# A change to a kernel

A Trainium2 kernel in raw Bass. Each change is traced through the code before it is run; then its result is given, and at the end why.

## The inputs

From the reference program:

~~~python
kernel_name = 'mk_macaron_d1_jaxref_r8_8e3625'
~~~

The reference program's inputs, by name, type and shape:

~~~text
L0_attn_hidden_states: float32 [8, 256, 128]
L0_attn_Wq: float32 [128, 128]
L0_attn_Wk: float32 [128, 128]
L0_attn_Wv: float32 [128, 128]
L0_attn_Wg: float32 [128, 128]
L0_attn_Wo: float32 [128, 128]
L0_attn_lepe_w: float32 [128, 1, 5]
L0_attn_lepe_b: float32 [128]
L0_ffn_Wr: float32 [128, 8]
L0_ffn_br: float32 [8]
L0_ffn_W1: float32 [8, 128, 512]
L0_ffn_b1: float32 [8, 512]
L0_ffn_W2: float32 [8, 512, 128]
L0_ffn_b2: float32 [8, 128]
~~~

## The kernel

This version passes the check below. Parts that the changes do not touch are left out, as marked.

~~~python
from contextlib import ExitStack
import numpy as np
import concourse.bass as bass
from concourse import mybir
P = 128
D = 128
TOKENS, SEQ = 2048, 256
HEADS, DK = 8, 16
EXPERTS, HIDDEN = 8, 512
HC = HIDDEN // P
GROUPS = 2
GT = TOKENS // GROUPS // P
# ... lines 13 to 19 left out
HALF = 512
TAPS = 5
EPS = 1e-5
WSCALE = 64.0
WCOLS = 4 * HIDDEN
# ... lines 25 to 29 left out
C_ID, C_MASK, C_COST, C_SINT = 0, 128, 256, 512
# ... lines 31 to 55 left out
def program(nc, x_in, wr_in, br_in, w1_in, b1_in, w2_in, b2_in, wattn_in, lepe_in, cf_in, ch_in, out):
    with ExitStack() as ctx:
        def sb(name, shape, dt=F32):
            return ctx.enter_context(nc.sbuf_tensor(name, shape, dt))
        def sem(name):
            return ctx.enter_context(nc.semaphore(name))
        sorted_x = nc.dram_tensor("sorted_x", [SLOTS, 2 * D], F16, kind="Internal").ap()
        sorted_y = nc.dram_tensor("sorted_y", [SLOTS, D], F32, kind="Internal").ap()
        bank = [ctx.enter_context(nc.psum_tensor(f"bank{i}", [P, 512], F32)) for i in range(8)]
        cf, ch = sb("cf", [P, C_END]), sb("ch", [P, 3 * P], F16)
        ident, mask = cf[:, C_ID:C_ID + P], cf[:, C_MASK:C_MASK + P]
        rank = cf[:, C_RANK:C_RANK + EXPERTS]
        ident16, before, ones16 = ch[:, 0:P], ch[:, P:2 * P], ch[:, 2 * P:3 * P]
# ... lines 69 to 71 left out
        lepe = sb("lepe", [P, TAPS + 1])
        w1f, w2f = sb("w1f", [P, EXPERTS, HIDDEN]), sb("w2f", [P, EXPERTS, HIDDEN])
        bf, bres = sb("bf", [P, HC + 1, P]), sb("bres", [P, HC + 1, P])
        bhi, bias = sb("bhi", [P, HC + 1, P], BF16), sb("bias", [P, HC + 1, P], BF16)
        table = sb("table", [P, EXPERTS, WCOLS], F16)
# ... lines 77 to 88 left out
        cnt, tiles = sb("cnt", [P, EXPERTS], I32), sb("tiles", [P, EXPERTS], I32)
        cum, first = sb("cum", [P, EXPERTS]), sb("first", [P, EXPERTS])
# ... lines 91 to 98 left out
        act = sb("act", [P, RING, HIDDEN])
        acth, actl = sb("acth", [P, RING, HIDDEN], F16), sb("actl", [P, RING, HIDDEN], F16)
        ybuf = sb("ybuf", [P, TURN, D])
        yback = [sb(f"yback{g}", [P, GT, D]) for g in range(GROUPS)]
        t1, t2, t3, t4 = (sb(f"t{i}", [P, HALF]) for i in range(4))
        qr, kr = sb("qr", [P, 2, HALF]), sb("kr", [P, HALF])
# ... lines 105 to 115 stand in the diff
        w2_loaded = [sem(f"w2_loaded{h}") for h in range(2)]
        bias_zeroed, bias_loaded = sem("bias_zeroed"), sem("bias_loaded")
# ... lines 118 to 124 stand in the diff
        onehot_ready, ranks_ready = sem("onehot_ready"), sem("ranks_ready")
        pos_ready, expert_ready, xs_ready = sem("pos_ready"), sem("expert_ready"), sem("xs_ready")
        isrow_ready = sem("isrow_ready")
        sorted_done = [sem(f"sorted_done{g}") for g in range(GROUPS)]
        back_done = [[sem(f"back_done{g}_{t}") for t in range(GT)] for g in range(GROUPS)]
        w_landed = [sem(f"w_landed{s}") for s in range(TURN)]
        x_landed = [sem(f"x_landed{q}") for q in range(2)]
        y_stored = [sem(f"y_stored{q}") for q in range(2)]
        tile_turned, tileT_ready = sem("tile_turned"), sem("tileT_ready")
        hid_ready, gelu_ready = sem("hid_ready"), sem("gelu_ready")
        acth_ready, actl_ready = sem("acth_ready"), sem("actl_ready")
        y_ready, y_copied = sem("y_ready"), sem("y_copied")
        q_ready, v_ready, gate_ready, k_ready, vrow_ready = (
            sem(n) for n in ("q_ready", "v_ready", "gate_ready", "k_ready", "vrow_ready"))
# ... lines 139 to 146 stand in the diff
        HE = [slice(h * EXPERTS // 2, (h + 1) * EXPERTS // 2) for h in range(2)]
        NORM = {(0, 0): 0, (0, 1): 1, ("a", 0): 2, ("a", 1): 3, (1, 0): 4, (1, 1): 5}
        ROUTED = {1: 1, 2: 2, 3: 2, 4: 2, 5: 3}
# ... lines 150 to 157 left out
        def _(sp):
            def load_rows(g):
                sp.dma_start(x[:, g * GT:(g + 1) * GT, :],
                             x_in[g * GT * P:(g + 1) * GT * P, :].rearrange("(t p) d -> p t d", p=P)
                             ).then_inc(x_in_sem[g], 16)
            def clear_slots(g):
                own = slice(g * GTILES * P, (g + 1) * GTILES * P)
                sp.dma_start(sorted_x[own, :].rearrange("(n p) d -> p n d", p=P),
                             zeros[:, None, :].to_broadcast([P, GTILES, 2 * D])).then_inc(slots_cleared[g], 16)
            load_rows(0)
            sp.dma_start(cf[:], cf_in).then_inc(consts_loaded, 16)
            sp.dma_start(ch[:], ch_in).then_inc(consts_loaded, 16)
            sp.dma_start(wr[:], wr_in).then_inc(consts_loaded, 16)
            sp.dma_start(br[:], br_in.to_broadcast([P, EXPERTS])).then_inc(consts_loaded, 16)
            for h in range(2):
                sp.dma_start(w1f[:, HE[h], :], w1_in[HE[h]].rearrange("e d h -> d e h")).then_inc(w1_loaded[h], 16)
            sp.wait_ge(zeros_set, 1)
            clear_slots(0)
            for h in range(2):
                sp.dma_start(w2f[:, HE[h], :].rearrange("p e (c d) -> p e c d", c=HC),
                             w2_in[HE[h]].rearrange("e (c p) d -> p e c d", p=P)).then_inc(w2_loaded[h], 16)
# ... lines 179 to 181 left out
            sp.dma_start(wattn[:], wattn_in).then_inc(attn_loaded, 16)
            sp.dma_start(lepe[:], lepe_in).then_inc(attn_loaded, 16)
            def load_tile_rows(f, i, q):
                if later(f, i):
                    sp.wait_ge(tile_turned, f * NT + i * TURN + (q * RING + RING - TURN))
                row = i * (TURN * P) + q * RING * P
                sp.dma_start(ringX[:, q * RING:(q + 1) * RING, :],
                             sorted_x[bass.ds(row, RING * P), :].rearrange("(t p) d -> p t d", p=P)).then_inc(x_landed[q], 16)
            def load_weights(f, i, s):
                tile = i * TURN + s
                e = sp.value_load(expert[0:1, bass.ds(tile, 1)], min_val=0, max_val=EXPERTS - 1)
                if later(f, i):
                    sp.wait_ge(y_ready, f * NT + i * TURN + (s + 1 - TURN))
                sp.dma_start(ringW[:, s, :], table[:, bass.ds(e, 1), :]).then_inc(w_landed[s], 16)
            def turn(f, i):
                for s in range(TURN):
# ... lines 198 to 205 stand in the diff
                turn(f, 0)
                turn(f, 1)
                sp.wait_ge(expert_ready, GROUPS * f + 2)
                sp.wait_ge(sorted_done[1], 16 * GT * (f + 1))
                with sp.Fori(2, TURNS) as i:
                    turn(f, i)
            for g in range(GROUPS):
                for t in range(0, GT, 2):
                    n = g * GT + t
                    sp.wait_ge(x_final, n + 2)
                    sp.dma_start(out[n * P:(n + 2) * P, :].rearrange("(t p) d -> p t d", p=P),
                                 x[:, n:n + 2, :]).then_inc(stored, 16)
            sp.wait_ge(stored, 16 * GROUPS * GT // 2)
        @block.gpsimd
        def _(pool):
            nc.gpsimd.memset(bf[:], 0.0).then_inc(bias_zeroed, 1)
            nc.gpsimd.memset(zeros[:], 0.0).then_inc(zeros_set, 1)
# ... lines 223 to 243 stand in the diff
            def rotate(a):
                pool.wait_ge(q_used, a + 1)
# ... lines 246 to 262 stand in the diff
                sc.wait_ge(stats_ready, k + 1)
                nc.scalar.activation(std[:], mv[:, :, 1], ACT.Sqrt, bias=eps[:]).then_inc(std_ready, 1)
            def norm(k, g, h):
                sc.wait_ge(xn_turned, 2 * k + h + 1)
                nc.scalar.copy(xnT[g][:, h * HALF:(h + 1) * HALF], bank[norm_bank(k, h)][:]).then_inc(xnT_ready, 1)
            def probability(f, g):
                sc.wait_ge(shifted_ready, GROUPS * f + g + 1)
                nc.scalar.activation(ex[:], ld[g][:], ACT.Exp).then_inc(exp_ready, 1)
            def turn_copy(f, i, s):
                n = f * NT + i * TURN + s
                sc.wait_ge(tile_turned, n + 1)
                if later(f, i) or s >= RING:
                    sc.wait_ge(hid_ready, n + (1 - RING))
                nc.scalar.copy(ringT[:, s % RING, :], bank[6 + s % 2][:, 0:P].bitcast(F16)).then_inc(tileT_ready, 1)
            def gelu(f, i, s):
                n = f * NT + i * TURN + s
                sc.wait_ge(hid_ready, n + 1)
                if later(f, i) or s >= RING:
                    sc.wait_ge(actl_ready, n + (1 - RING))
                nc.scalar.activation(act[:, s % RING, :], bank[s % RING][:], ACT.Gelu, scale=1.0 / WSCALE).then_inc(gelu_ready, 1)
            def y_copy(f, i, s):
                q = s // RING
                sc.wait_ge(y_ready, f * NT + i * TURN + s + 1)
                if s % RING == 0 and later(f, i):
                    sc.wait_ge(y_stored[q], f * (16 * TURNS) + i * 16)
                nc.scalar.activation(ybuf[:, s, :], bank[3 + s % 2][:, 0:D], ACT.Copy, scale=1.0 / WSCALE).then_inc(y_copied, 1)
                if s % RING == RING - 1:
                    sc.wait_ge(y_copied, f * NT + i * TURN + s + 1)
                    row = i * (TURN * P) + q * RING * P
                    sc.dma_start(sorted_y[bass.ds(row, RING * P), :].rearrange("(t p) d -> p t d", p=P),
                                 ybuf[:, q * RING:(q + 1) * RING, :]).then_inc(y_stored[q], 16)
            def step(f, i, s, first=False, last=False):
                if not last or s + 3 < TURN:
                    turn_copy(f, *ahead(i, s, 3))
                if not first or s:
# ... lines 298 to 305 stand in the diff
                    norm(NORM["a", 0], 0, s - 3)
                if last and s == 4:
                    probability(f, 1)
            def experts(f):
# ... lines 310 to 313 left out
                for s in range(TURN):
                    step(f, 0, s, first=True)
                with sc.Fori(1, TURNS - 1) as i:
# ... lines 317 to 321 left out
            def values(a):
                sc.wait_ge(v_ready, a + 1)
                if a:
                    sc.wait_ge(conv_done, a)
                for b in range(2):
# ... lines 327 to 341 stand in the diff
                sc.dma_start(bf[rows, 0:HC, :], b1_in.rearrange("e (c p) -> e c p", p=P)).then_inc(bias_loaded, 16)
# ... lines 343 to 358 stand in the diff
            for a in range(4):
                if a == 1:
                    deviations(NORM["a", 1])
                    for h in range(2):
                        norm(NORM["a", 1], 1, h)
                if a == 2:
# ... lines 365 to 371 stand in the diff
            probability(1, 0)
            experts(1)
        @block.vector
        def _(v):
            steps = [0]
            def link(ins):
                steps[0] += 1
                ins.then_inc(dve_step, 1)
                v.wait_ge(dve_step, steps[0])
            def stats(k, g):
                for t in range(GT):
                    last = nc.vector.bn_stats(bn[:, t, :], x[:, g * GT + t, :])
                link(last)
# ... lines 385 to 387 left out
            def norm(k, g, h):
                if h == 0:
                    v.wait_ge(std_ready, k + 1)
                    link(nc.vector.reciprocal(rstd[:], std[:]))
                    if k:
                        v.wait_ge(xn_turned, 2 * k)
                for t in range(4 * h, 4 * h + 4):
                    last = nc.vector.tensor_scalar(xn[:, t, :], x[:, g * GT + t, :], mv[:, t, 0:1], rstd[:, t:t + 1],
                                                   ALU.subtract, ALU.mult)
                last.then_inc(xn_ready, 1)
            def split(k, f, g):
                v.wait_ge(xn_ready, 2 * k + 2)
                link(nc.vector.tensor_copy(xs[g][:, :, 0:D], xn[:]))
                nc.vector.tensor_tensor(xs[g][:, :, D:2 * D], xn[:], xs[g][:, :, 0:D], ALU.subtract).then_inc(xs_ready, 1)
            def choose(f, g):
                n = GROUPS * f + g
                v.wait_ge(logits_ready, n + 1)
                all3 = [P, GT, EXPERTS]
                link(nc.vector.tensor_tensor(lg[:], bank[5][:, 0:GE].rearrange("p (t e) -> p t e", t=GT),
                                             br[:, None, :].to_broadcast(all3), ALU.add))
                link(nc.vector.tensor_reduce(top[:], lg[:], X, ALU.max))
                nc.vector.tensor_tensor(ld[g][:], lg[:], top[:, :, None].to_broadcast(all3), ALU.subtract).then_inc(shifted_ready, 1)
                v.wait_ge(shifted_ready, n + 1)
                link(nc.vector.scalar_tensor_tensor(out=score[:], in0=ld[g][:], scalar=0.0, in1=rank[:, None, :].to_broadcast(all3),
                                                    op0=ALU.is_ge, op1=ALU.mult))
                link(nc.vector.tensor_reduce(best[:], score[:], X, ALU.max))
                nc.vector.tensor_tensor(onehot[:], score[:], best[:, :, None].to_broadcast(all3), ALU.is_equal).then_inc(onehot_ready, 1)
            def weigh(f, g):
                v.wait_ge(exp_ready, GROUPS * f + g + 1)
                link(nc.vector.tensor_reduce(exsum[:], ex[:], X, ALU.add))
                link(nc.vector.reciprocal(exsum[:], exsum[:]))
                link(nc.vector.tensor_scalar(coef[g][:], exsum[:], 0.5, None, ALU.mult))
            def place(f, g):
                n = GROUPS * f + g
                all3 = [P, GT, EXPERTS]
                v.wait_ge(ranks_ready, n + 1)
                link(nc.vector.tensor_scalar(cnt[:], bank[5][:, 2 * GE:2 * GE + EXPERTS], float(P - 1), None, ALU.add))
                link(nc.vector.tensor_scalar(tiles[:], cnt[:], P.bit_length() - 1, None, ALU.logical_shift_right))
                link(nc.vector.tensor_tensor_scan(cum[:], ones1[:], tiles[:], 0.0, ALU.mult, ALU.add))
                link(nc.vector.tensor_tensor(first[:], cum[:], tiles[:], ALU.subtract))
                link(nc.vector.tensor_scalar(first[:], first[:], float(P), float(g * GTILES * P), ALU.mult, ALU.add))
                link(nc.vector.tensor_tensor(posw[:], bank[5][:, GE:2 * GE].rearrange("p (t e) -> p t e", t=GT),
                                             first[:, None, :].to_broadcast(all3), ALU.add))
                link(nc.vector.tensor_tensor(posw[:], posw[:], onehot[:], ALU.mult))
                link(nc.vector.tensor_reduce(posf[:], posw[:], X, ALU.add))
                nc.vector.tensor_copy(pos[g][:], posf[:]).then_inc(pos_ready, 1)
                own, tile3 = slice(g * GTILES, (g + 1) * GTILES), [P, GTILES, EXPERTS]
                link(nc.vector.tensor_tensor(over[:], cum[:, None, :].to_broadcast(tile3),
                                             cf[:, C_TILE:C_TILE + GTILES, None].to_broadcast(tile3), ALU.is_le))
                link(nc.vector.tensor_reduce(owner[:], over[:], X, ALU.add))
                nc.vector.tensor_scalar(expert[:, own], owner[:], float(EXPERTS - 1), None, ALU.min).then_inc(expert_ready, 1)
                nc.vector.tensor_scalar(isrow[:, own], owner[:], float(EXPERTS - 1), cf[:, C_PART + 2:C_PART + 3],
                                        ALU.min, ALU.is_equal).then_inc(isrow_ready, 1)
            def biases():
                v.wait_ge(bias_loaded, 16 * 6)
                link(nc.vector.tensor_scalar(bf[:], bf[:], WSCALE, None, ALU.mult))
                link(nc.vector.tensor_copy(bhi[:], bf[:]))
                link(nc.vector.scalar_tensor_tensor(out=bres[:], in0=bhi[:], scalar=cf[:, C_PART:C_PART + 1], in1=bf[:],
                                                    op0=ALU.mult, op1=ALU.add))
# ... lines 447 to 457 stand in the diff
                if later(f, i) or s >= RING:
                    v.wait_ge(y_ready, n + (1 - RING))
                nc.vector.tensor_copy(acth[:, r, :], act[:, r, :]).then_inc(acth_ready, 1)
                v.wait_ge(acth_ready, n + 1)
                nc.vector.tensor_tensor(actl[:, r, :], act[:, r, :], acth[:, r, :], ALU.subtract).then_inc(actl_ready, 1)
# ... lines 463 to 473 stand in the diff
                for s in range(TURN):
                    act_split(f, TURNS - 1, s)
                    if s < 2:
                        add_ffn(f, 0, s)
                    if f == 0 and s == 1:
                        stats(NORM["a", 0], 0)
                    if f == 0 and s in (2, 3):
                        norm(NORM["a", 0], 0, s - 2)
            def add_ffn(f, g, h):
                for t in range(4 * h, 4 * h + 4):
                    v.wait_ge(back_done[g][t], 16 * (f + 1))
                    last = nc.vector.scalar_tensor_tensor(out=x[:, g * GT + t, :], in0=yback[g][:, t, :], scalar=coef[g][:, t:t + 1],
                                                          in1=x[:, g * GT + t, :], op0=ALU.mult, op1=ALU.add)
                    if f == 1:
                        last.then_inc(x_final, 1)
                if f == 0:
                    link(last)
            seq3 = [P, 2, SEQ]
            def two(ap):
                return ap.rearrange("p (b s) -> p b s", b=2)
            def rope(products, banks, tables, used, a, done):
                if a:
                    v.wait_ge(done, a)
                for t, b, c in zip(products, banks, tables):
                    last = nc.vector.tensor_tensor(two(t[:]), two(bank[b][:]), cf[:, None, c:c + SEQ].to_broadcast(seq3), ALU.mult)
# ... lines 499 to 501 left out
                rope((t1, t2), (0, 1), (C_COST, C_SINT), q_used, a, qr_ready)
            def rope_k(a):
                v.wait_ge(k_ready, a + 1)
# ... lines 505 to 515 stand in the diff
                v.wait_ge(kv_ready, a + 1)
# ... lines 517 to 533 stand in the diff
                v.wait_ge(proj_ready, a + 1)
                rows = x[:, 4 * a:4 * a + 4, :]
                nc.vector.tensor_tensor(rows, bank[7][:].rearrange("p (t c) -> p t c", t=4), rows, ALU.add).then_inc(x_updated, 1)
            v.wait_ge(consts_loaded, 16 * 4)
            v.wait_ge(pool_set, 1)
            v.wait_ge(x_in_sem[0], 16)
            stats(0, 0)
# ... lines 541 to 554 stand in the diff
                norm(1, 1, h)
            experts(0)
            v.wait_ge(attn_loaded, 32)
            rope_q(0)
            rope_k(0)
# ... lines 560 to 570 stand in the diff
                    weigh(0, 1)
                    for h in range(2):
                        add_ffn(0, 1, h)
                    stats(NORM["a", 1], 1)
                    for h in range(2):
                        norm(NORM["a", 1], 1, h)
                if a == 1:
                    v.wait_ge(x_updated, 2)
                    stats(NORM[1, 0], 0)
# ... lines 580 to 593 stand in the diff
                add_ffn(1, 1, h)
        @block.tensor
        def _(pe):
            def norm(k, g, h):
                pe.wait_ge(xn_ready, 2 * k + h + 1)
                if k:
                    pe.wait_ge(xnT_ready, 2 * k + h)
                    if h == 0:
                        pe.wait_ge(pos_ready, ROUTED[k])
                for t in range(4):
                    last = nc.tensor.transpose(bank[norm_bank(k, h)][:, t * P:(t + 1) * P], xn[:, 4 * h + t, :], ident)
                last.then_inc(xn_turned, 1)
            def logits(k, f, g):
                pe.wait_ge(xnT_ready, 2 * k + 2)
                for t in range(GT):
                    last = nc.tensor.matmul(bank[5][:, t * EXPERTS:(t + 1) * EXPERTS], xnT[g][:, t * P:(t + 1) * P], wr[:],
                                            start=True, stop=True)
                last.then_inc(logits_ready, 1)
            def ranks(f, g):
                pe.wait_ge(onehot_ready, GROUPS * f + g + 1)
                hot = onehot[:].rearrange("p t e -> p (t e)")
                nc.tensor.matmul(bank[5][:, GE:2 * GE], before, hot, start=True, stop=False, skip_group_check=True)
                for d in range(1, GT):
                    nc.tensor.matmul(bank[5][:, GE + d * EXPERTS:2 * GE], ones16, hot[:, 0:GE - d * EXPERTS], start=False, stop=False,
                                     skip_group_check=True)
                for t in range(GT):
                    last = nc.tensor.matmul(bank[5][:, 2 * GE:2 * GE + EXPERTS], ones16, onehot[:, t, :], start=False,
                                            stop=(t == GT - 1), skip_group_check=True)
                last.then_inc(ranks_ready, 1)
# ... lines 623 to 632 left out
            def hidden(f, i, s):
# ... lines 634 to 638 left out
                hb, w, r = bank[s % RING], ringW[:, s, :], s % RING
                xh, xl = ringT[:, r, 0:P], ringT[:, r, P:2 * P]
                for c in range(HC):
                    nc.tensor.matmul(hb[:, c * P:(c + 1) * P], bias[:, c, :], isrow[:, bass.ds(i * TURN + s, 1)].to_broadcast([P, P]),
                                     start=(c == 0), stop=False, skip_group_check=True)
                for c in range(HC):
                    o = hb[:, c * P:(c + 1) * P]
                    hi, lo = w[:, c * P:(c + 1) * P], w[:, HIDDEN + c * P:HIDDEN + (c + 1) * P]
# ... lines 647 to 650 left out
            def project(f, i, s):
# ... lines 652 to 655 left out
                o, w = bank[3 + s % 2][:, 0:D], ringW[:, s, 2 * HIDDEN:]
                nc.tensor.matmul(o, isrow[:, bass.ds(i * TURN + s, 1)].to_broadcast([P, P]), bias[:, HC, :], start=True, stop=False)
                for c in range(HC):
                    hi, lo = w[:, c * P:(c + 1) * P], w[:, HIDDEN + c * P:HIDDEN + (c + 1) * P]
# ... lines 660 to 663 left out
                last.then_inc(y_ready, 1)
            def step(f, i, s, first=False, last=False):
                if not last or s + 3 < TURN:
# ... lines 667 to 677 stand in the diff
                project(f, i, s)
            def experts(f):
                for s in range(3):
# ... lines 681 to 686 left out
                for s in range(TURN):
                    step(f, 0, s, first=True)
# ... lines 689 to 697 left out
            def rows_of(b, w, a):
                for t in range(4):
                    last = nc.tensor.matmul(bank[b][:, t * P:(t + 1) * P], transposed(a, t), wattn[:, w, :], start=True, stop=True)
                return last
            def queries_keys(a):
# ... lines 703 to 705 left out
                    pe.wait_ge(k_used, a)
                pe.wait_ge(xnT_ready, 2 * NORM["a", a // 2] + a % 2 + 1)
                nc.tensor.matmul(bank[0][:], wattn[:, 0, :], transposed(a), start=True, stop=True)
# ... lines 709 to 718 stand in the diff
            def keys_values(a):
# ... lines 720 to 726 stand in the diff
                                                vrow[:, 2 * b + t, :], start=(t == 0), stop=(t == 1))
                last.then_inc(kv_ready, 1)
# ... lines 729 to 740 stand in the diff
                    last = nc.tensor.matmul(bank[7][:, t * P:(t + 1) * P], gated[:, t * P:(t + 1) * P], wattn[:, 6, :],
                                            start=True, stop=True)
                last.then_inc(proj_ready, 1)
            pe.wait_ge(consts_loaded, 16 * 4)
            for h in range(2):
                norm(0, 0, h)
            logits(0, 0, 0)
            ranks(0, 0)
            experts(0)
# ... lines 750 to 774 stand in the diff
def kernel(**inputs):
    import concourse.bacc as bacc
    from concourse.bass_utils import run_bass_kernel_spmd
# ... lines 778 to 781 left out
    swap = (np.arange(P) // DK) * DK + (np.arange(P) + DK // 2) % DK
    q, k = turned("L0_attn_Wq"), turned("L0_attn_Wk")
    wattn = np.stack([q, q[:, swap], turned("L0_attn_Wv"), turned("L0_attn_Wg"), k, k[:, swap], turned("L0_attn_Wo")], axis=1)
    lepe = np.concatenate([arr("L0_attn_lepe_w").reshape(D, TAPS), arr("L0_attn_lepe_b").reshape(D, 1)], axis=1)
    cf, ch = constants()
    arrays = {
# ... lines 788 to 790 left out
        "wattn_in": np.ascontiguousarray(wattn), "lepe_in": np.ascontiguousarray(lepe), "cf_in": cf, "ch_in": ch,
# ... lines 792 to 797 left out
    return r.results[0]["out"].reshape(TOKENS // SEQ, SEQ, D)
~~~

## The check

Each version is built for the chip and then run in the instruction-level simulator with its race detector on. The run must end, and the outputs must be finite and agree with the reference within bounds. A version can fail by a data race, a semaphore race, a deadlock, NaN or inf, wrong values, a read of memory that it has not written, or a refusal by the build. The simulator fills memory that was never written with NaN and refuses most reads of bytes that still belong to an earlier tile. The race detector takes semaphore waits and drains, with what follows from them, as order. Queue order serves between TensorE's matmuls and transposes, except in the row-tile case below; on another engine it does not order a compute instruction's write after an earlier compute instruction's read, whatever the distance. It also counts as data races, when nothing orders them, two engines on one PSUM bank and 32-partition quadrant, reads included; two matmuls from different row tiles of one tiling mode into one bank and quadrant; and two Pool instructions in which different Q7 cores both read or both write the same 16 partitions, the cores being counted from each operand's start partition. A wait on an engine's compute instruction covers its earlier compute instructions. Most reads of SBUF or PSUM bytes last written under another tensor's name are refused, padding included.

## Change 1, to the kernel above

~~~diff
--- before.py
+++ after.py
@@ -105,11 +105,12 @@
         vpad, vsum = sb("vpad", [P, 2, SEQ + TAPS - 1]), sb("vsum", [P, 2, 2])
         gate = sb("gate", [P, 2, HALF])
         vrow = sb("vrow", [P, 4, P + 1])
-        kvm, ksm = sb("kvm", [P, 2, P]), sb("ksm", [P, 2, P])
-        den, rden = sb("den", [P, 2, SEQ]), sb("rden", [P, 2, SEQ])
-        local, att = sb("local", [P, 2, SEQ]), sb("att", [P, 2, SEQ])
+        kvm, ksm = sb("kvm", [P, 2, P]), sb("ksm", [P, 2, HEADS])
+        den, rden = sb("den", [P, 4, HEADS]), sb("rden", [P, 4, HEADS])
+        rspread, num = sb("rspread", [P, 4 * HEADS, DK]), sb("num", [P, 2, SEQ])
+        edge = [sb(f"edge{i}", [P, 2, SEQ]) for i in range(2)]
+        local, att = sb("local", [P, 2, 2, SEQ]), sb("att", [P, 2, SEQ])
         gated = sb("gated", [P, HALF])
-        seqlen = sb("seqlen", [P, 1])
         x_in_sem = [sem(f"x_loaded{g}") for g in range(GROUPS)]
         consts_loaded, attn_loaded = sem("consts_loaded"), sem("attn_loaded")
         w1_loaded = [sem(f"w1_loaded{h}") for h in range(2)]
@@ -118,7 +119,8 @@
         zeros_set, pool_set = sem("zeros_set"), sem("pool_set")
         slots_cleared = [sem(f"slots_cleared{g}") for g in range(GROUPS)]
         w1_high, w2_high, bias_ready = sem("w1_high"), sem("w2_high"), sem("bias_ready")
-        w1_low, w2_low = sem("w1_low"), sem("w2_low")
+        w1_scaled = sem("w1_scaled")
+        low_pool, low_dve = sem("low_pool"), sem("low_dve")
         stats_ready, std_ready, xn_ready = sem("stats_ready"), sem("std_ready"), sem("xn_ready")
         xn_turned, xnT_ready = sem("xn_turned"), sem("xnT_ready")
         logits_ready, shifted_ready, exp_ready = sem("logits_ready"), sem("shifted_ready"), sem("exp_ready")
@@ -139,8 +141,10 @@
         q_used, k_used, conv_done = sem("q_used"), sem("k_used"), sem("conv_done")
         qr_ready, kr_ready, vpad_ready, gate_copied, vrow_copied = (
             sem(n) for n in ("qr_ready", "kr_ready", "vpad_ready", "gate_copied", "vrow_copied"))
-        kv_ready, kvm_ready, nd_ready, den_copied, att_ready = (
-            sem(n) for n in ("kv_ready", "kvm_ready", "nd_ready", "den_copied", "att_ready"))
+        kv_ready, kvm_ready, den_ready, rden_ready, rspread_ready, num_ready, att_ready = (
+            sem(n) for n in ("kv_ready", "kvm_ready", "den_ready", "rden_ready", "rspread_ready", "num_ready", "att_ready"))
+        num_copied, rdenT_ready = sem("num_copied"), sem("rdenT_ready")
+        edge_ready, edge_added = sem("edge_ready"), sem("edge_added")
         gated_ready, proj_ready, x_updated = sem("gated_ready"), sem("proj_ready"), sem("x_updated")
         x_final, stored = sem("x_final"), sem("stored")
         dve_step, pool_step = sem("dve_step"), sem("pool_step")
@@ -198,8 +202,8 @@
                     if s % RING == 0:
                         load_tile_rows(f, i, s // RING)
                     load_weights(f, i, s)
-            sp.wait_ge(w1_low, 2)
-            sp.wait_ge(w2_low, 2)
+            sp.wait_ge(low_pool, 1)
+            sp.wait_ge(low_dve, 3)
             for f in range(2):
                 sp.wait_ge(expert_ready, GROUPS * f + 1)
                 sp.wait_ge(sorted_done[0], 16 * GT * (f + 1))
@@ -223,21 +227,20 @@
             nc.gpsimd.memset(vpad[:], 0.0)
             nc.gpsimd.memset(ones1[:], 1.0)
             nc.gpsimd.memset(eps[:], EPS)
-            nc.gpsimd.memset(seqlen[:], float(SEQ))
             nc.gpsimd.memset(vrow[:], 1.0).then_inc(pool_set, 1)
-            def sort_out(f, g):
+            def sort_out(f, g, tiles):
                 pool.wait_ge(xs_ready, GROUPS * f + g + 1)
                 pool.wait_ge(pos_ready, GROUPS * f + g + 1)
                 pool.wait_ge(slots_cleared[g], 16)
-                for t in range(GT):
+                for t in tiles:
                     nc.gpsimd.indirect_dma_start(
                         out=sorted_x, out_offset=bass.IndirectOffsetOnAxis(ap=pos[g][:, t:t + 1], axis=0),
                         in_=xs[g][:, t, :], in_offset=None).then_inc(sorted_done[g], 16)
-            def sort_back(f, g):
+            def sort_back(f, g, tiles):
                 tiles_before = f * NT + (g + 1) * GTILES
                 for q in range(2):
                     pool.wait_ge(y_stored[q], 16 * ((tiles_before // RING + 1 - q) // 2))
-                for t in range(GT):
+                for t in tiles:
                     nc.gpsimd.indirect_dma_start(
                         out=yback[g][:, t, :], out_offset=None, in_=sorted_y[0:(g + 1) * GTILES * P, :],
                         in_offset=bass.IndirectOffsetOnAxis(ap=pos[g][:, t:t + 1], axis=0)).then_inc(back_done[g][t], 16)
@@ -246,17 +249,33 @@
                 nc.gpsimd.tensor_tensor(qr[:, a % 2, :], t1[:], t2[:], ALU.add).then_inc(qr_ready, 1)
                 pool.wait_ge(k_used, a + 1)
                 nc.gpsimd.tensor_tensor(kr[:], t3[:], t4[:], ALU.add).then_inc(kr_ready, 1)
-            sort_out(0, 0)
-            sort_out(0, 1)
-            sort_back(0, 0)
+            def add_edges(a):
+                pool.wait_ge(edge_ready, 2 * a + 2)
+                if a > 1:
+                    pool.wait_ge(gated_ready, a - 1)
+                nc.gpsimd.tensor_tensor(local[:, a % 2, :, :], edge[0][:], edge[1][:], ALU.add).then_inc(edge_added, 1)
+            every, early, late = range(GT), range(GT // 2), range(GT // 2, GT)
+            pool.wait_ge(w1_high, 1)
+            nc.gpsimd.tensor_tensor(table[:, HE[0], HIDDEN:2 * HIDDEN], w1f[:, HE[0], :], table[:, HE[0], 0:HIDDEN],
+                                    ALU.subtract).then_inc(low_pool, 1)
+            sort_out(0, 0, every)
+            sort_out(0, 1, every)
+            sort_back(0, 0, every)
             rotate(0)
-            sort_back(0, 1)
-            for a in range(1, 4):
-                rotate(a)
-            sort_out(1, 0)
-            sort_out(1, 1)
-            sort_back(1, 0)
-            sort_back(1, 1)
+            add_edges(0)
+            sort_back(0, 1, early)
+            rotate(1)
+            sort_back(0, 1, late)
+            add_edges(1)
+            rotate(2)
+            add_edges(2)
+            rotate(3)
+            sort_out(1, 0, early)
+            add_edges(3)
+            sort_out(1, 0, late)
+            sort_out(1, 1, every)
+            sort_back(1, 0, every)
+            sort_back(1, 1, every)
         @block.scalar
         def _(sc):
             def deviations(k):
@@ -298,8 +317,9 @@
                     y_copy(f, *ahead(i, s, -1))
                 if not last or s + 2 < TURN:
                     gelu(f, *ahead(i, s, 2))
-                if first and s < 2:
-                    norm(NORM[f, 1], 1, s)
+                if first and s == 0:
+                    for h in range(2):
+                        norm(NORM[f, 1], 1, h)
                 if last and s == 2 and f == 0:
                     deviations(NORM["a", 0])
                 if last and s in (3, 4) and f == 0:
@@ -327,15 +347,27 @@
                     last = nc.scalar.activation(vpad[:, b, 2:2 + SEQ], bank[4][:, b * SEQ:(b + 1) * SEQ], ACT.Copy,
                                                 accum_out=vsum[:, a % 2, b:b + 1])
                 last.then_inc(vpad_ready, 1)
+                sc.wait_ge(vpad_ready, a + 1)
+                if a:
+                    sc.wait_ge(edge_added, a)
+                nc.scalar.activation(edge[0][:], vpad[:, :, 0:SEQ], ACT.Identity, scale=lepe[:, 0:1],
+                                     bias=lepe[:, TAPS:TAPS + 1]).then_inc(edge_ready, 1)
+                nc.scalar.activation(edge[1][:], vpad[:, :, TAPS - 1:TAPS - 1 + SEQ], ACT.Copy,
+                                     scale=lepe[:, TAPS - 1:TAPS]).then_inc(edge_ready, 1)
                 sc.wait_ge(vrow_ready, a + 1)
                 nc.scalar.copy(vrow[:, :, 0:P], bank[0][:].rearrange("p (t c) -> p t c", t=4)).then_inc(vrow_copied, 1)
                 sc.wait_ge(gate_ready, a + 1)
                 nc.scalar.copy(gate[:, a % 2, :], bank[1][:]).then_inc(gate_copied, 1)
-            def denominators(a):
+            def spread(a):
+                sc.wait_ge(rden_ready, a + 1)
+                nc.scalar.copy(rspread[:], rden[:].rearrange("p t h -> p (t h)")[:, :, None].to_broadcast([P, 4 * HEADS, DK])
+                               ).then_inc(rspread_ready, 1)
+            def numerators(a):
+                sc.wait_ge(num_ready, 2 * a + 2)
                 for b in range(2):
-                    sc.wait_ge(nd_ready, 2 * a + b + 1)
-                    nc.scalar.activation(den[:, b, :], bank[7 - b][:, SEQ:2 * SEQ], ACT.Identity,
-                                         bias=seqlen[:]).then_inc(den_copied, 1)
+                    last = nc.scalar.activation(num[:, b, :], bank[7][:, b * SEQ:(b + 1) * SEQ], ACT.Identity,
+                                                bias=vsum[:, a % 2, b:b + 1])
+                last.then_inc(num_copied, 1)
             sc.wait_ge(bias_zeroed, 1)
             for k in range(3):
                 rows = slice(EXPERTS * k, EXPERTS * (k + 1))
@@ -343,16 +375,19 @@
                 sc.dma_start(bf[rows, HC, :], b2_in).then_inc(bias_loaded, 16)
             sc.wait_ge(pool_set, 1)
             deviations(0)
+            sc.wait_ge(w1_loaded[0], 16)
+            nc.scalar.activation(w1f[:, HE[0], :], w1f[:, HE[0], :], ACT.Copy, scale=WSCALE).then_inc(w1_scaled, 1)
             for h in range(2):
                 norm(0, 0, h)
-            for h in range(2):
-                sc.wait_ge(w1_loaded[h], 16)
-                nc.scalar.activation(table[:, HE[h], 0:HIDDEN], w1f[:, HE[h], :], ACT.Copy, scale=WSCALE).then_inc(w1_high, 1)
-            probability(0, 0)
+            sc.wait_ge(w1_scaled, 1)
+            nc.scalar.copy(table[:, HE[0], 0:HIDDEN], w1f[:, HE[0], :]).then_inc(w1_high, 1)
+            sc.wait_ge(w1_loaded[1], 16)
+            nc.scalar.activation(table[:, HE[1], 0:HIDDEN], w1f[:, HE[1], :], ACT.Copy, scale=WSCALE).then_inc(w1_high, 1)
             for h in range(2):
                 sc.wait_ge(w2_loaded[h], 16)
                 nc.scalar.activation(table[:, HE[h], 2 * HIDDEN:3 * HIDDEN], w2f[:, HE[h], :], ACT.Copy,
                                      scale=WSCALE).then_inc(w2_high, 1)
+            probability(0, 0)
             deviations(1)
             experts(0)
             values(0)
@@ -365,7 +400,8 @@
                     deviations(NORM[1, 0])
                     for h in range(2):
                         norm(NORM[1, 0], 0, h)
-                denominators(a)
+                spread(a)
+                numerators(a)
                 if a < 3:
                     values(a + 1)
             deviations(NORM[1, 1])
@@ -447,11 +483,11 @@
                 link(nc.vector.tensor_copy(bhi[:], bres[:]))
                 nc.vector.scalar_tensor_tensor(out=bias[:], in0=bhi[:], scalar=cf[:, C_PART + 1:C_PART + 2], in1=bres[:],
                                                op0=ALU.mult, op1=ALU.add).then_inc(bias_ready, 1)
-            def low_halves(weights, high, high_done, low_done, h):
+            def low_halves(weights, high, high_done, h):
                 v.wait_ge(high_done, h + 1)
                 nc.vector.scalar_tensor_tensor(out=table[:, HE[h], high + HIDDEN:high + 2 * HIDDEN], in0=weights[:, HE[h], :],
                                                scalar=WSCALE, in1=table[:, HE[h], high:high + HIDDEN],
-                                               op0=ALU.mult, op1=ALU.subtract).then_inc(low_done, 1)
+                                               op0=ALU.mult, op1=ALU.subtract).then_inc(low_dve, 1)
             def act_split(f, i, s):
                 n, r = f * NT + i * TURN + s, s % RING
                 v.wait_ge(gelu_ready, n + 1)
@@ -463,11 +499,14 @@
             def experts(f):
                 for s in range(TURN):
                     act_split(f, 0, s)
+                    if s == 1:
+                        choose(f, 1)
                     if s == 2:
                         split(NORM[f, 1], f, 1)
+                    if s == 3:
+                        place(f, 1)
                     if s == 4:
-                        choose(f, 1)
-                place(f, 1)
+                        weigh(f, 0)
                 with v.Fori(1, TURNS - 1) as i:
                     for s in range(TURN):
                         act_split(f, i, s)
@@ -505,11 +544,11 @@
                 rope((t3, t4), (2, 3), (C_COSR, C_SINR), k_used, a, kr_ready)
             def conv(a):
                 v.wait_ge(vpad_ready, a + 1)
-                link(nc.vector.tensor_scalar(local[:], vpad[:, :, 0:SEQ], lepe[:, 0:1], lepe[:, TAPS:TAPS + 1], ALU.mult, ALU.add))
-                for k in range(1, TAPS):
-                    last = nc.vector.scalar_tensor_tensor(out=local[:], in0=vpad[:, :, k:k + SEQ], scalar=lepe[:, k:k + 1],
-                                                          in1=local[:], op0=ALU.mult, op1=ALU.add)
-                    if k < TAPS - 1:
+                v.wait_ge(edge_added, a + 1)
+                for k in range(1, TAPS - 1):
+                    last = nc.vector.scalar_tensor_tensor(out=local[:, a % 2, :, :], in0=vpad[:, :, k:k + SEQ], scalar=lepe[:, k:k + 1],
+                                                          in1=local[:, a % 2, :, :], op0=ALU.mult, op1=ALU.add)
+                    if k < TAPS - 2:
                         link(last)
                 last.then_inc(conv_done, 1)
             def mask_kv(a):
@@ -517,17 +556,19 @@
                 for b in range(2):
                     kv = bank[6][:, b * (P + 1):(b + 1) * (P + 1)]
                     nc.vector.tensor_tensor(kvm[:, b, :], kv[:, 0:P], mask, ALU.mult)
-                    last = nc.vector.tensor_scalar(ksm[:, b, :], mask, kv[:, P:P + 1], None, ALU.mult)
+                    last = nc.vector.tensor_scalar(ksm[:, b, :], mask[:, 0:P:DK], kv[:, P:P + 1], None, ALU.mult)
                 last.then_inc(kvm_ready, 1)
+            def invert(a):
+                v.wait_ge(den_ready, a + 1)
+                link(nc.vector.tensor_scalar(den[:].rearrange("p t h -> p (t h)"), bank[6][:, 0:4 * HEADS], float(SEQ), None, ALU.add))
+                nc.vector.reciprocal(rden[:], den[:]).then_inc(rden_ready, 1)
             def attend(a):
-                for b in range(2):
-                    v.wait_ge(den_copied, 2 * a + b + 1)
-                    link(nc.vector.reciprocal(rden[:, b, :], den[:, b, :]))
-                    nc.vector.scalar_tensor_tensor(out=att[:, b, :], in0=bank[7 - b][:, 0:SEQ], scalar=vsum[:, a % 2, b:b + 1],
-                                                   in1=rden[:, b, :], op0=ALU.add, op1=ALU.mult).then_inc(att_ready, 1)
-                v.wait_ge(att_ready, 2 * a + 2)
+                v.wait_ge(num_copied, a + 1)
+                v.wait_ge(rdenT_ready, a + 1)
+                nc.vector.tensor_tensor(att[:], num[:], two(bank[6][:]), ALU.mult).then_inc(att_ready, 1)
+                v.wait_ge(att_ready, a + 1)
                 v.wait_ge(conv_done, a + 1)
-                link(nc.vector.tensor_tensor(att[:], att[:], local[:], ALU.add))
+                link(nc.vector.tensor_tensor(att[:], att[:], local[:, a % 2, :, :], ALU.add))
                 v.wait_ge(gate_copied, a + 1)
                 nc.vector.tensor_tensor(two(gated[:]), att[:], two(gate[:, a % 2, :]), ALU.mult).then_inc(gated_ready, 1)
             def add_attention(a):
@@ -541,14 +582,12 @@
             for h in range(2):
                 norm(0, 0, h)
             split(0, 0, 0)
+            biases()
             choose(0, 0)
             place(0, 0)
-            weigh(0, 0)
-            for h in range(2):
-                low_halves(w1f, 0, w1_high, w1_low, h)
-            biases()
-            for h in range(2):
-                low_halves(w2f, 2 * HIDDEN, w2_high, w2_low, h)
+            low_halves(w1f, 0, w1_high, 1)
+            for h in range(2):
+                low_halves(w2f, 2 * HIDDEN, w2_high, h)
             v.wait_ge(x_in_sem[1], 16)
             stats(1, 1)
             for h in range(2):
@@ -560,11 +599,17 @@
             conv(0)
             for a in range(4):
                 mask_kv(a)
+                if a == 2:
+                    choose(1, 0)
                 if a < 3:
                     rope_q(a + 1)
+                invert(a)
+                if a < 3:
+                    rope_k(a + 1)
+                if a == 2:
+                    place(1, 0)
                 attend(a)
                 if a < 3:
-                    rope_k(a + 1)
                     conv(a + 1)
                 add_attention(a)
                 if a == 0:
@@ -580,14 +625,10 @@
                     for h in range(2):
                         norm(NORM[1, 0], 0, h)
                     split(NORM[1, 0], 1, 0)
-                if a == 2:
-                    choose(1, 0)
-                    place(1, 0)
             v.wait_ge(x_updated, 4)
             stats(NORM[1, 1], 1)
             for h in range(2):
                 norm(NORM[1, 1], 1, h)
-            weigh(1, 0)
             experts(1)
             weigh(1, 1)
             for h in range(2):
@@ -667,11 +708,12 @@
                     turn(f, *ahead(i, s, 3))
                 if not last or s + 2 < TURN:
                     hidden(f, *ahead(i, s, 2))
-                if first and s < 2:
-                    norm(NORM[f, 1], 1, s)
+                if first and s == 0:
+                    for h in range(2):
+                        norm(NORM[f, 1], 1, h)
+                if first and s == 1:
+                    logits(NORM[f, 1], f, 1)
                 if first and s == 2:
-                    logits(NORM[f, 1], f, 1)
-                if first and s == 4:
                     ranks(f, 1)
                 if last and f == 0 and s in (3, 4):
                     norm(NORM["a", 0], 0, s - 3)
@@ -709,10 +751,11 @@
                 nc.tensor.matmul(bank[1][:], wattn[:, 1, :], transposed(a), start=True, stop=True).then_inc(q_ready, 1)
                 rows_of(2, 4, a)
                 rows_of(3, 5, a).then_inc(k_ready, 1)
-            def values_gate(a):
+            def values(a):
                 if a:
                     pe.wait_ge(vpad_ready, a)
                 nc.tensor.matmul(bank[4][:], wattn[:, 2, :], transposed(a), start=True, stop=True).then_inc(v_ready, 1)
+            def rows_gate(a):
                 pe.wait_ge(q_used, a + 1)
                 rows_of(0, 2, a).then_inc(vrow_ready, 1)
                 nc.tensor.matmul(bank[1][:], wattn[:, 3, :], transposed(a), start=True, stop=True).then_inc(gate_ready, 1)
@@ -720,7 +763,7 @@
                 pe.wait_ge(kr_ready, a + 1)
                 pe.wait_ge(vrow_copied, a + 1)
                 if a:
-                    pe.wait_ge(att_ready, 2 * a)
+                    pe.wait_ge(att_ready, a)
                 for b in range(2):
                     for t in range(2):
                         last = nc.tensor.matmul(bank[6][:, b * (P + 1):(b + 1) * (P + 1)], kr[:, (2 * b + t) * P:(2 * b + t + 1) * P],
@@ -729,12 +772,21 @@
             def fractions(a):
                 pe.wait_ge(qr_ready, a + 1)
                 pe.wait_ge(kvm_ready, a + 1)
+                for t in range(4):
+                    last = nc.tensor.matmul(bank[6][:, t * HEADS:(t + 1) * HEADS], qr[:, a % 2, t * P:(t + 1) * P], ksm[:, t // 2, :],
+                                            start=True, stop=True)
+                last.then_inc(den_ready, 1)
                 if a:
                     pe.wait_ge(x_updated, a)
                 for b in range(2):
-                    q = qr[:, a % 2, b * SEQ:(b + 1) * SEQ]
-                    nc.tensor.matmul(bank[7 - b][:, 0:SEQ], kvm[:, b, :], q, start=True, stop=True)
-                    nc.tensor.matmul(bank[7 - b][:, SEQ:2 * SEQ], ksm[:, b, :], q, start=True, stop=True).then_inc(nd_ready, 1)
+                    nc.tensor.matmul(bank[7][:, b * SEQ:(b + 1) * SEQ], kvm[:, b, :], qr[:, a % 2, b * SEQ:(b + 1) * SEQ],
+                                     start=True, stop=True).then_inc(num_ready, 1)
+            def turn_reciprocals(a):
+                pe.wait_ge(rspread_ready, a + 1)
+                for t in range(4):
+                    last = nc.tensor.transpose(bank[6][:, t * P:(t + 1) * P],
+                                               rspread[:, t * HEADS:(t + 1) * HEADS, :].rearrange("p h d -> p (h d)"), ident)
+                last.then_inc(rdenT_ready, 1)
             def output(a):
                 pe.wait_ge(gated_ready, a + 1)
                 for t in range(4):
@@ -750,25 +802,28 @@
             pe.wait_ge(attn_loaded, 32)
             pe.wait_ge(y_copied, NT)
             queries_keys(0)
-            values_gate(0)
+            values(0)
+            rows_gate(0)
             for a in range(4):
                 keys_values(a)
                 if a == 1:
                     for h in range(2):
                         norm(NORM["a", 1], 1, h)
+                if a == 2:
+                    for h in range(2):
+                        norm(NORM[1, 0], 0, h)
+                    logits(NORM[1, 0], 1, 0)
                 if a < 3:
                     queries_keys(a + 1)
                 if a == 2:
-                    for h in range(2):
-                        norm(NORM[1, 0], 0, h)
+                    ranks(1, 0)
                 fractions(a)
                 if a < 3:
-                    values_gate(a + 1)
-                if a == 2:
-                    logits(NORM[1, 0], 1, 0)
+                    values(a + 1)
+                turn_reciprocals(a)
+                if a < 3:
+                    rows_gate(a + 1)
                 output(a)
-                if a == 2:
-                    ranks(1, 0)
             pe.wait_ge(gate_copied, 4)
             pe.wait_ge(x_updated, 4)
             experts(1)
~~~

### Trace

1. Hunks, in order.
 - Buffers: `ksm` narrows to [P,2,HEADS]; `den`, `rden` become [P,4,HEADS]; `rspread`, `num`, `edge` are new; `local` is doubled; `seqlen` goes.
 - Semaphores: `low_pool`, `low_dve`, `w1_scaled`, `den_ready`, `rden_ready`, `rspread_ready`, `num_ready`, `num_copied`, `rdenT_ready`, `edge_ready`, `edge_added`.
 - SP: waits `low_pool` 1 and `low_dve` 3.
 - Pool: the first w1 low half, `add_edges`, split gather and scatter loops.
 - Scalar: both norm halves at s=0, two edge taps, `spread`, `numerators`, w1 scaled in place, a later `probability(0, 0)`.
 - Vector: `choose`, `place`, `weigh` moved; three conv taps; `invert`; a new `attend`; `biases` earlier.
 - PE: norm, logits and ranks moved; `values_gate` split; denominators in bank 6; numerators in bank 7; `turn_reciprocals`.

2. Space. The old pieces take ksm 1024 + den/rden 4096 + local 2048 + att 2048 = 9216 bytes. The new take 64 + 256 + 2048 + 2048 + 4096 + 4096 + 2048 = 14656. Growth is about 5.3 KiB per partition. Several allocations are left out, so no exact total can be formed. The large visible ones (weights 32 KiB, table 32 KiB, and so on) do not by themselves reach the 208 KiB that the Trainium skill's SBUF page gives as usable.

3. Weights. Scalar scales `w1f[:, HE[0], :]` in place, increments `w1_scaled`, waits for it, copies to the table and raises `w1_high` to 1. Pool waits 1 and subtracts scaled weight minus high half, the same value as before. Scalar raises `w1_high` to 2 with half 1. Vector's `low_halves(w1f, 0, w1_high, 1)` waits 2 and reads unscaled half 1, multiplied by WSCALE. Is half 0 scaled twice? Vector no longer touches it. `low_dve` gets 1 + 2 = 3, `low_pool` 1; the SP counts match. Pool's operands are all SBUF.

4. First experts turn, f=0. The banks `bank[s % RING]`, `bank[3 + s % 2]` and `bank[6 + s % 2]` suggest RING=3, and `q = s // RING` with two q gives TURN=6. Could the moved `choose(f, 1)` lock up?
 - PE step 0: turn 3, hidden 2, norm halves, project 0. Its second half waits `xnT_ready` 2k+1, which scalar's step 0 gives after gelu 2, before any y copy.
 - PE step 1: turn 4, hidden 3, logits, project 1. Vector has done act_split 0 and 1, so `choose` gets `logits_ready` with no debt to PE.
 - PE step 2: hidden 4, then ranks on `onehot_ready`, which vector has given. Vector's act_split 3 needs gelu 3, done in scalar step 1 after y_copy 0. `place` then gets `ranks_ready`.
 No cycle. `norm_bank` is left out; whichever bank it names, the `xnT_ready` waits hold the halves apart.

5. Router buffers. `onehot` is rewritten at s=1; its readers, `ranks(f, 0)` and the `posw` multiply, were awaited by `ranks_ready` and `link`. `ex` is written by `probability(f, 0)`, read by `weigh(f, 0)` at s=4 and rewritten in the last turn; scalar gelus of intervening turns wait on `actl_ready` increments after `weigh`. Counts of `exp_ready` are 1, 2, 3, 4, and `weigh(1, 0)` waits 3. `coef[0]` is ready before `add_ffn(f, 0)` in the last turn.

6. Edge taps. Scalar waits `vpad_ready` a+1, and `edge_added` a before rewriting `edge`. Pool waits `edge_ready` 2a+2: 2, 4, 6, 8. Does the next `vpad` write race with scalar's own reads? It waits `conv_done` a; conv(a-1) waited `edge_added` a, which followed both edge activations, so it is ordered. `lepe` reaches scalar through `v_ready`, since PE waited `attn_loaded` 32. Tap 0 carries the bias, tap 4 is edge 1, and vector adds k=1, 2, 3: five taps in all.

7. `local[:, a % 2]`. add_edges(2) waits `gated_ready` 1, which attend(0) issues after its linked read of `local`. add_edges(3) waits 2. Conv reads after `edge_added` a+1. No open overwrite.

8. Bank 6 for one a. keys_values waits `att_ready` a (one increment per attend now). mask_kv reads, then `kvm_ready`. PE writes 32 denominator columns, then `den_ready`. invert reads, then `rden_ready`; scalar spreads, then `rspread_ready`; PE transposes into all 512 columns, then `rdenT_ready`; attend reads, then `att_ready`. Each handover is a wait, so no two engines meet there.

9. Bank 7. Numerators wait `x_updated` a; scalar waits `num_ready` 2a+2, so both matmuls have finished before its read. output(a) follows `gated_ready`, which follows `num_copied`. `vsum` is scalar's own accumulator output, read after its `vpad_ready` wait; its rewrite at a+2 waits `conv_done` a+2, which conv(a+1) gives after attend(a).

10. New buffer reuse. `rspread` at a+1 follows `rden_ready` a+2, behind PE's earlier transposes. `rden` at a+1 follows `den_ready` a+2, behind PE's wait on `rspread_ready` a+1. `num` at a+1 follows `x_updated` a+1. `den` is rewritten after attend's `rdenT_ready` wait, which implies the reciprocal finished.

11. Values. `mask[:, 0:P:DK]` takes one column per head, so the token-by-head matmul is the old denominator without repetition. `float(SEQ)` is added in `invert`; spreading by 16 and transposing 128 (h d) columns gives [channel, token]. att = (kv·q + vsum)·reciprocal, as before. The vector multiply has one PSUM input, as the Trainium skill's PSUM page requires.

12. a=0 across engines. Vector: mask_kv, rope_q(1), invert, rope_k(1), attend, conv(1), add_attention, add_ffn(0, 1). Pool: rotate(0), add_edges(0), early gathers, rotate(1), late gathers, add_edges(1). rotate(1) needs rope_k(1), which precedes attend. conv(1) needs add_edges(1), hence values(1) on scalar after numerators(0); PE's values(1) precedes turn_reciprocals(0). No cycle. The gathers come before `add_ffn` asks for them.

13. a=2. PE: keys_values, norm 4 (`xn_ready` from vector's a=1), logits, queries_keys(3), ranks, fractions. Vector: mask_kv, choose, rope_q(3), invert, rope_k(3), place, attend. Scalar does norm 4 before spread(2). Ranks get `onehot_ready` 3 before PE reaches the denominators. Pool's early scatter waits `pos_ready` 3, given before attend(2) and therefore before conv(3) needs add_edges(3). `pos[0]` is rewritten after `back_done[0]` was awaited.

14. a=3 and the tail. values(3) gives `edge_ready` 8; conv(3) completes; `sorted_done[0]` reaches 32·GT only after the late scatter, which is what SP awaits. PE waits `x_updated` 4 and `gate_copied` 4 before experts(1), so banks 0 to 7 are free.

15. Legality. The Trainium skill's ScalarE page allows scale and bias as [128,1] operands; `ACT.Copy` with a pointer scale is the least usual new form, and nothing printed forbids it. Pool's new operations touch SBUF only, with all operands starting at partition 0.

16. Weighing. No fault remains. The riskiest new access is PE's full-bank transpose into bank 6 after vector's denominator read; `pe.wait_ge(rspread_ready, a + 1)` closes it. The residual doubts are unseen bank choices and the builder's treatment of the new activation form. The forecast is a pass.

Verdict before the run: it passes the check (chance of passing: 85 in 100).

### Result

The version passed the check.

## Why change 1 passed

A near version deadlocked:

~~~text
DeadlockException: Deadlock detected!
simulate(): machine quiescent with 52 timeline(s) still parked — deadlock:
  core 0 I-1371: parked on SemWait { wait: SyncWait { sync_type: semaphore, id: 186, ant_name: Some("rden_ready"), wait_mode: sem_ge_imm, wait_value: Some(1), wait_reg: None }, receive_overhead_ns: 8 }
  core 0 I-2007: parked on SemWait { wait: SyncWait { sync_type: semaphore, id: 193, ant_name: Some("edge_added"), wait_mode: sem_ge_imm, wait_value: Some(1), wait_reg: None }, receive_overhead_ns: 7 }
[cut]
~~~

From that version to this one:

~~~diff
--- before.py
+++ after.py
@@ -263,8 +263,8 @@
             sort_back(0, 0, every)
             rotate(0)
+            add_edges(0)
             sort_back(0, 1, early)
             rotate(1)
             sort_back(0, 1, late)
-            add_edges(0)
             add_edges(1)
             rotate(2)
~~~

The order of Pool's queue is where this could most easily have broken. Vector runs `rope_q(0)`, `rope_k(0)`, `conv(0)`, and only then the loop with `mask_kv(0)` and `rope_q(1)`. `conv(0)` now waits `v.wait_ge(edge_added, a + 1)`, that is 1, which only `add_edges(0)` can give. Pool's `rotate(1)` waits `q_used` 2, which only `rope_q(1)` gives, behind `conv(0)`. So `add_edges(0)` must stand before `rotate(1)`. In the passing version it stands directly after `rotate(0)`, whose inputs Vector issues before `conv(0)`; its own wait, `edge_ready` 2, comes from Scalar's `values(0)`, which needs nothing from `conv(0)`.

The near version put `add_edges(0)` after `rotate(1)`. Its message shows a wait for `edge_added` 1, which fits `conv(0)`, and one for `rden_ready` 1, which fits Scalar's `spread(0)`, starved because `invert(0)` lies behind `conv(0)`. The message is cut, so Pool's park at `rotate(1)` is likely rather than printed. The rule is from the code: each engine's program stops at an unmet wait, so an increment placed behind a wait that depends on it never arrives. Later rounds hold likewise: `add_edges(1)` precedes `rotate(2)`, and `add_edges(2)` precedes `rotate(3)`.

The trace in hindsight. The forecast was right. Step 12 came nearest to deciding it: it walked the cross-engine order, but began Vector at `mask_kv` and so left out `conv(0)`, the first consumer of `edge_added`. It checked `conv(1)` against `add_edges(1)` and did not state that `add_edges(0)` must precede `rotate(1)`. Step 16 ranked the bank 6 transpose as the riskiest access; its closing wait on `rspread_ready` is sound, but the near version failed elsewhere. Steps 2 and 4 left space and `norm_bank` open because lines were left out, and step 15 left the pointer scale with `ACT.Copy` open; the pass settles these for the build and the simulator. A run on a chip is not run.

To carry over. When a stage of a Vector chain is moved to Pool, check for the first trip, prologue calls included, that Pool's new work precedes every Pool wait that Vector can satisfy only after consuming that work.
